# A change to a kernel

A Trainium2 kernel in Tile for eight cores. Each change is traced through the code before it is run; then its result is given, and at the end why.

## The inputs

From the reference program:

~~~python
kernel_name = 'mk_xattn_ffn_d1_seqx_r4_77a25b'
~~~

The reference program's inputs, by name, type and shape, before any split over the cores:

~~~text
x: bfloat16 [4, 1024, 256]
ctx_1024: bfloat16 [4, 154, 256]
L0_xattn_ln_m_g: bfloat16 [256]
L0_xattn_ln_m_b: bfloat16 [256]
L0_xattn_ln_l_g: bfloat16 [256]
L0_xattn_ln_l_b: bfloat16 [256]
L0_xattn_Wq: bfloat16 [256, 1024]
L0_xattn_Wkv: bfloat16 [256, 2048]
L0_xattn_Wout: bfloat16 [1024, 256]
L0_ffn_Wg: bfloat16 [256, 8]
L0_ffn_bg: bfloat16 [8]
L0_ffn_W1: bfloat16 [8, 256, 1024]
L0_ffn_b1: bfloat16 [8, 1024]
L0_ffn_W2: bfloat16 [8, 1024, 256]
L0_ffn_b2: bfloat16 [8, 256]
~~~

## The kernel

This version passes the check below.

~~~python
from contextlib import ExitStack
from concourse import mybir, bass
from concourse.replica_groups import get_cc_xor_peer_info
F32 = mybir.dt.float32
BF = mybir.dt.bfloat16
I32 = mybir.dt.int32
AF = mybir.ActivationFunctionType
ALU = mybir.AluOpType
AX = mybir.AxisListType
R_MAX, R_MIN = 1e25, 1e-30
def input_shard_spec():
    return {
        "x": (("core_a", "core_b"), None, None),
        "ctx_1024": (("core_a", "core_b"), None, None),
    }
def exact(tc, ins, xown, gbf, idn, wg, bgr, pri, w1, w2, b1f, fin):
    nc = tc.nc
    x, ctx = ins["x"], ins["ctx_1024"]
    EPS = 1e-5
    KS = [128] * 9 + [26]
    with (
        tc.sbuf_pool(name="ec", bufs=1) as cp,
        tc.sbuf_pool(name="ew", bufs=1) as wp,
        tc.psum_pool(name="es", bufs=1) as ps,
        tc.psum_pool(name="eg", bufs=2) as pg,
    ):
        src = cp.tile([128, 10, 256], BF, name="src")
        nc.vector.memset(src[:, 9, :], 0.0)
        nc.sync.dma_start(out=src[:, 0:8, :], in_=x[0].rearrange("(t p) d -> p t d", p=128))
        nc.sync.dma_start(out=src[:, 8, :], in_=ctx[0, 0:128, :])
        nc.sync.dma_start(out=src[0:26, 9, :], in_=ctx[0, 128:154, :])
        wq = cp.tile([128, 2, 1024], BF, name="wq")
        nc.sync.dma_start(out=wq[:], in_=ins["L0_xattn_Wq"].rearrange("(k p) n -> p k n", p=128))
        wkv = cp.tile([128, 2, 2048], BF, name="wkv")
        nc.sync.dma_start(out=wkv[:], in_=ins["L0_xattn_Wkv"].rearrange("(k p) n -> p k n", p=128))
        wo = cp.tile([128, 8, 256], BF, name="wo")
        nc.sync.dma_start(out=wo[:], in_=ins["L0_xattn_Wout"].rearrange("(j p) n -> p j n", p=128))
        b2 = cp.tile([8, 256], BF, name="b2")
        nc.sync.dma_start(out=b2[:], in_=ins["L0_ffn_b2"][:, :])
        def norms(n, get, dst, a, b, nm):
            mv = cp.tile([128, n, 2], F32, name=nm + "v")
            r = cp.tile([128, n], F32, name=nm + "r")
            for t in range(n):
                st = wp.tile([128, 6], F32, name="st")
                nc.vector.bn_stats(out=st[:], in_=get(t))
                nc.vector.bn_aggr(out=mv[:, t, :], in_=st[:])
            nc.gpsimd.tensor_scalar(out=r[:], in0=mv[:, :, 1], scalar1=a, scalar2=b, op0=ALU.mult, op1=ALU.add)
            nc.scalar.activation(r[:], r[:], AF.Sqrt)
            nc.vector.reciprocal(r[:], r[:])
            for t in range(n):
                nc.gpsimd.tensor_scalar(out=dst[:, t, :], in0=get(t), scalar1=mv[:, t, 0:1], scalar2=r[:, t:t + 1], op0=ALU.subtract, op1=ALU.mult)
        latT = cp.tile([128, 2, 1280], BF, name="latT")
        ownT = cp.tile([128, 2, 512], BF, name="ownT")
        xh = cp.tile([128, 12, 256], BF, name="xh")
        ch = cp.tile([128, 2, 256], BF, name="ch")
        norms(12, lambda t: src[:, t, :] if t < 8 else xown[:, t - 8, :], xh, 1.0 + EPS, EPS * EPS, "nx")
        norms(2, lambda t: src[:, 8 + t, :], ch, 1.0, EPS, "nc")
        for t in range(14):
            hat = xh[:, t, :] if t < 12 else ch[:, t - 12, :]
            dst, c0 = (ownT, (t - 8) * 128) if 8 <= t < 12 else (latT, (t if t < 8 else t - 4) * 128)
            g = pg.tile([128, 2, 128], BF, name="g")
            gi = 0 if t < 12 else 2
            for k in range(2):
                nc.tensor.transpose(g[:, k, :], hat[:, k * 128:(k + 1) * 128], idn[:])
                nc.scalar.activation(dst[:, k, c0:c0 + 128], g[:, k, :], AF.Identity, bias=gbf[:, gi + 1, k:k + 1], scale=gbf[:, gi, k:k + 1])
        OT = cp.tile([128, 8, 512], BF, name="OT")
        for j in range(8):
            KT = wp.tile([128, 1178], BF, name="KT")
            QT = wp.tile([128, 512], BF, name="QT")
            V = wp.tile([128, 10, 128], BF, name="V")
            for c0, n in ((0, 512), (512, 512), (1024, 154)):
                g = pg.tile([128, 512], F32, name="g")
                for k in range(2):
                    nc.tensor.matmul(g[:, 0:n], wkv[:, k, j * 128:(j + 1) * 128], latT[:, k, c0:c0 + n], start=(k == 0), stop=(k == 1))
                nc.scalar.copy(KT[:, c0:c0 + n], g[:, 0:n])
            g = pg.tile([128, 512], F32, name="g")
            for k in range(2):
                nc.tensor.matmul(g[:], wq[:, k, j * 128:(j + 1) * 128], ownT[:, k, :], start=(k == 0), stop=(k == 1))
            nc.scalar.copy(QT[:], g[:])
            for t0, n in ((0, 4), (4, 4), (8, 2)):
                g = pg.tile([128, 4, 128], F32, name="g")
                for t in range(n):
                    for k in range(2):
                        nc.tensor.matmul(g[:, t, :], latT[:, k, (t0 + t) * 128:(t0 + t + 1) * 128], wkv[:, k, 1024 + j * 128:1024 + (j + 1) * 128], start=(k == 0), stop=(k == 1))
                nc.scalar.copy(V[:, t0:t0 + n, :], g[:, 0:n, :])
            Or = wp.tile([128, 4, 2, 64], F32, name="Or")
            sm = wp.tile([128, 4, 2, 1], F32, name="sm")
            for i in range(2):
                hs = slice(64 * i, 64 * i + 64)
                for q in range(4):
                    S = ps.tile([128, 1178], F32, name="S")
                    for c0, n in ((0, 512), (512, 512), (1024, 154)):
                        nc.tensor.matmul(S[:, c0:c0 + n], QT[hs, q * 128:(q + 1) * 128], KT[hs, c0:c0 + n], start=True, stop=True)
                    Sb = wp.tile([128, 1178], F32, name="Sb", bufs=1)
                    nc.scalar.copy(Sb[:], S[:])
                    m = wp.tile([128, 1], F32, name="m")
                    nc.vector.reduce_max(m[:], Sb[:], axis=AX.X)
                    nc.gpsimd.tensor_scalar(out=m[:], in0=m[:], scalar1=-0.125, scalar2=None, op0=ALU.mult)
                    P = wp.tile([128, 1178], BF, name="P")
                    nc.scalar.activation(P[:], Sb[:], AF.Exp, bias=m[:], scale=0.125, accum_out=sm[:, q, i, :])
                    T = ps.tile([128, 10, 128], BF, name="T")
                    PT = wp.tile([128, 10, 128], BF, name="PT")
                    for t in range(10):
                        nc.tensor.transpose(T[0:KS[t], t, :], P[:, t * 128:t * 128 + KS[t]], idn[:])
                    nc.scalar.copy(PT[:, 0:9, :], T[:, 0:9, :])
                    nc.scalar.copy(PT[0:26, 9, :], T[0:26, 9, :])
                    O = ps.tile([128, 64], F32, name="O")
                    for t in range(10):
                        nc.tensor.matmul(O[:], PT[0:KS[t], t, :], V[0:KS[t], t, hs], start=(t == 0), stop=(t == 9))
                    nc.scalar.copy(Or[:, q, i, :], O[:])
            On = wp.tile([128, 4, 2, 64], BF, name="On")
            nc.vector.reciprocal(sm[:], sm[:])
            nc.gpsimd.tensor_tensor(On[:], Or[:], sm[:].to_broadcast([128, 4, 2, 64]), op=ALU.mult)
            g = pg.tile([128, 512], BF, name="g")
            for q in range(4):
                nc.tensor.transpose(g[:, q * 128:(q + 1) * 128], On[:, q].rearrange("p a b -> p (a b)"), idn[:])
            nc.scalar.copy(OT[:, j, :], g[:])
        x1 = cp.tile([128, 4, 256], F32, name="x1")
        def add(q, g, scale):
            y = wp.tile([128, 256], F32, name="y")
            nc.scalar.activation(y[:], g[:], AF.Copy, scale=scale)
            nc.gpsimd.tensor_tensor(x1[:, q, :], y[:], x1[:, q, :], op=ALU.add)
        nc.gpsimd.tensor_copy(x1[:], xown[:])
        for q in range(4):
            g = pg.tile([128, 256], F32, name="g")
            for j in range(8):
                nc.tensor.matmul(g[:], OT[:, j, q * 128:(q + 1) * 128], wo[:, j, :], start=(j == 0), stop=(j == 7))
            add(q, g, 1.0)
        xn = cp.tile([128, 4, 256], BF, name="xn")
        norms(4, lambda t: x1[:, t, :], xn, 1.0, EPS, "nz")
        xnT = cp.tile([128, 2, 512], BF, name="xnT")
        for k in range(2):
            g = pg.tile([128, 512], BF, name="g")
            for t in range(4):
                nc.tensor.transpose(g[:, t * 128:(t + 1) * 128], xn[:, t, k * 128:(k + 1) * 128], idn[:])
            nc.scalar.copy(xnT[:, k, :], g[:])
        ones = cp.tile([1, 128], BF, name="ones")
        nc.vector.memset(ones[:], 1.0)
        g = pg.tile([128, 4, 8], F32, name="g")
        for t in range(4):
            nc.tensor.matmul(g[:, t, :], ones[:], bgr[:], start=True, stop=False)
            for k in range(2):
                nc.tensor.matmul(g[:, t, :], xnT[:, k, t * 128:(t + 1) * 128], wg[:, k, :], start=False, stop=(k == 1))
        mx = cp.tile([128, 4, 1], F32, name="mx")
        lg = cp.tile([128, 4, 8], F32, name="lg")
        oh = cp.tile([128, 4, 8], F32, name="oh")
        ex = cp.tile([128, 4, 8], F32, name="ex")
        wt = cp.tile([128, 4, 1], F32, name="wt")
        nc.vector.reduce_max(mx[:], g[:], axis=AX.X)
        nc.vector.tensor_tensor(lg[:], g[:], mx[:].to_broadcast([128, 4, 8]), op=ALU.subtract)
        nc.scalar.activation(ex[:], lg[:], AF.Exp)
        nc.vector.reduce_sum(wt[:], ex[:], axis=AX.X)
        nc.vector.reciprocal(wt[:], wt[:])
        nc.vector.scalar_tensor_tensor(out=oh[:], in0=lg[:], scalar=0.0, in1=pri[:], op0=ALU.is_ge, op1=ALU.mult)
        nc.vector.reduce_max(mx[:], oh[:], axis=AX.X)
        nc.vector.tensor_tensor(oh[:], pri[:], mx[:].to_broadcast([128, 4, 8]), op=ALU.is_equal)
        ohb = cp.tile([128, 4, 8], BF, name="ohb")
        nc.vector.tensor_copy(ohb[:], oh[:])
        nc.vector.tensor_tensor(oh[:], oh[:], wt[:].to_broadcast([128, 4, 8]), op=ALU.mult)
        g = pg.tile([8, 512], BF, name="g")
        for t in range(4):
            nc.tensor.transpose(g[0:8, t * 128:(t + 1) * 128], ohb[:, t, :], idn[:])
        ohT = cp.tile([8, 512], BF, name="ohT")
        nc.vector.tensor_copy(ohT[:], g[:])
        for q in range(4):
            g = pg.tile([128, 256], F32, name="g")
            nc.tensor.matmul(g[:], ohT[:, q * 128:(q + 1) * 128], b2[:], start=True, stop=True)
            add(q, g, wt[:, q, :])
        for e in range(8):
            hT = wp.tile([128, 8, 512], BF, name="hT")
            for c in range(8):
                g = pg.tile([128, 512], F32, name="g")
                for k in range(2):
                    nc.tensor.matmul(g[:], w1[:, e, k, c * 128:(c + 1) * 128], xnT[:, k, :], start=(k == 0), stop=(k == 1))
                nc.scalar.activation(hT[:, c, :], g[:], AF.Silu, bias=b1f[:, e, c:c + 1])
            for q in range(4):
                g = pg.tile([128, 256], F32, name="g")
                for c in range(8):
                    nc.tensor.matmul(g[:], hT[:, c, q * 128:(q + 1) * 128], w2[:, e, c, :], start=(c == 0), stop=(c == 7))
                add(q, g, oh[:, q, e:e + 1])
        nc.gpsimd.tensor_copy(fin[:], x1[:])
def kernel(tc, ins, outs):
    nc = tc.nc
    out = outs[0][:, :, :].flatten_outer_dims()
    x, ctx = ins["x"], ins["ctx_1024"]
    with (
        tc.sbuf_pool(name="const", bufs=1) as cp,
        tc.sbuf_pool(name="work", bufs=2) as wp,
        ExitStack() as att,
    ):
        ppool = att.enter_context(tc.sbuf_pool(name="pp", bufs=4))
        ap = att.enter_context(tc.sbuf_pool(name="ap", bufs=1))
        ps = att.enter_context(tc.psum_pool(name="ps", bufs=2))
        po = att.enter_context(tc.psum_pool(name="po", bufs=1))
        pg = att.enter_context(tc.psum_pool(name="pg", bufs=2))
        def load(eng, shape, src, nm, pool=None):
            t = (pool or cp).tile(shape, BF, name=nm)
            eng.dma_start(out=t[:], in_=src)
            return t
        xs = ap.tile([128, 8, 256], BF, name="xs")
        for g in range(2):
            nc.sync.dma_start(out=xs[:, g * 4:g * 4 + 4, :], in_=x[0, g * 512:(g + 1) * 512, :].rearrange("(t p) d -> p t d", p=128))
        one = cp.tile([128, 1], F32, name="one")
        nc.vector.memset(one[:], 1.0)
        dmy = cp.tile([128, 1], F32, name="dmy")
        gb = cp.tile([128, 4, 2], BF, name="gb")
        cs = ap.tile([128, 2, 256], BF, name="cs")
        nc.scalar.dma_start(out=cs[:, 0, :], in_=ctx[0, 0:128, :])
        nc.scalar.dma_start(out=cs[0:26, 1, :], in_=ctx[0, 128:154, :])
        nc.scalar.preload_act_table_set("natural_log_exp_and_others")
        nc.scalar.activation(dmy[:], one[:], AF.Exp)
        for i, nm in enumerate(("ln_l_g", "ln_l_b", "ln_m_g", "ln_m_b")):
            eng = nc.sync if i < 2 else nc.scalar
            eng.dma_start(out=gb[:, i, :], in_=ins["L0_xattn_" + nm].rearrange("(k p) -> p k", p=128))
        pid = nc.sync.partition_id()
        own0 = nc.sync.snap((pid % 2) * 512)
        wkv = ins["L0_xattn_Wkv"].rearrange("(k p) n -> p k n", p=128)
        wk = load(nc.sync, [128, 2, 512], wkv[:, :, bass.ds(own0, 512)], "wk", ap)
        wq = load(nc.sync, [128, 2, 512], ins["L0_xattn_Wq"].rearrange("(k p) n -> p k n", p=128)[:, :, bass.ds(own0, 512)], "wq", ap)
        wv = load(nc.sync, [128, 2, 512], wkv[:, :, bass.ds(nc.sync.snap(own0 + 1024), 512)], "wv", ap)
        xown = load(nc.sync, [128, 4, 256], x[0, bass.ds(own0, 512), :].rearrange("(t p) d -> p t d", p=128), "xown")
        wo = load(nc.sync, [128, 4, 256], ins["L0_xattn_Wout"][bass.ds(own0, 512), :].rearrange("(j p) n -> p j n", p=128), "wo")
        wg = load(nc.sync, [128, 2, 8], ins["L0_ffn_Wg"].rearrange("(k p) n -> p k n", p=128), "wg")
        bgr = load(nc.sync, [1, 8], ins["L0_ffn_bg"][None, :], "bgr")
        b2 = load(nc.sync, [128, 8, 2], ins["L0_ffn_b2"].rearrange("e (c p) -> p e c", p=128), "b2")
        b1 = load(nc.sync, [128, 8, 8], ins["L0_ffn_b1"].rearrange("e (c p) -> p e c", p=128), "b1")
        b1z = cp.tile([128, 1024], BF, name="b1z")
        nc.gpsimd.memset(b1z[:], 0.0)
        nc.sync.dma_start(out=b1z[0:8, :], in_=ins["L0_ffn_b1"][:, :])
        b1f = cp.tile([128, 8, 8], F32, name="b1f")
        b2f = cp.tile([128, 8, 2], F32, name="b2f")
        w1 = cp.tile([128, 8, 2, 1024], BF, name="w1")
        w2 = cp.tile([128, 8, 8, 256], BF, name="w2")
        for e in range(8):
            nc.sync.dma_start(out=w1[:, e, :, :], in_=ins["L0_ffn_W1"][e].rearrange("(k p) n -> p k n", p=128))
            nc.sync.dma_start(out=w2[:, e, :, :], in_=ins["L0_ffn_W2"][e].rearrange("(k p) n -> p k n", p=128))
        EPS = 1e-5
        wz = cp.tile([128, 512], BF, name="wz")
        nc.vector.memset(wz[:], 0.0)
        def warm(pool, name, n, rhs=None, lhsT=None):
            z = pool.tile([128, 512], F32, name=name)
            lhsT = wz[:, 0:128] if lhsT is None else lhsT
            for _ in range(n):
                nc.tensor.matmul(z[0:lhsT.shape[1], :], lhsT, wz[:] if rhs is None else rhs, start=True, stop=True)
        warm(pg, "g", 12)
        idn = cp.tile([128, 128], BF, name="idn")
        nc.gpsimd.memset(idn[:], 0.0)
        nc.gpsimd.affine_select(out=idn[:], in_=idn[:], pattern=[[-1, 128]], compare_op=ALU.not_equal, fill=1.0, base=0, channel_multiplier=1)
        allf = cp.tile([128, 4, 8, 256], BF, name="allf")
        latT = ap.tile([128, 2, 1184], BF, name="latT")
        nc.gpsimd.memset(latT[:, :, 1178:1184], 0.0)
        V = ap.tile([128, 9, 8, 65], BF, name="V")
        Vt = ap.tile([128, 2, 2, 65], BF, name="Vt")
        mv = cp.tile([128, 10, 2], F32, name="mv")
        nc.vector.memset(mv[:, 8:10, :], 1.0)
        sd = cp.tile([128, 10], F32, name="sd")
        rs = cp.tile([128, 10], F32, name="rs")
        nmx = cp.tile([128, 10], F32, name="nmx")
        xh = ap.tile([128, 10, 256], BF, name="xh")
        gbf = cp.tile([128, 4, 2], F32, name="gbf")
        XA, XB = 1.0 + EPS, EPS * EPS
        eps = cp.tile([128, 2], F32, name="eps")
        nc.vector.memset(eps[:, 0:1], EPS)
        nc.vector.memset(eps[:, 1:2], XB)
        def lnT(t0, n, col, gi, parts):
            for t in range(t0, t0 + n):
                p = parts[t - t0]
                src = xs[:, t, :] if t < 8 else cs[0:p, t - 8, :]
                if t in (1, 5):
                    nc.scalar.activation(xh[0:p, t, :], src, AF.Identity, bias=nmx[0:p, t:t + 1], scale=rs[0:p, t:t + 1])
                    continue
                nc.vector.tensor_scalar(out=xh[0:p, t, :], in0=src, scalar1=mv[0:p, t, 0:1], scalar2=rs[0:p, t:t + 1], op0=ALU.subtract, op1=ALU.mult)
            w = sum(parts)
            tp = pg.tile([128, 2, 512], BF, name="g")
            for k in range(2):
                c = 0
                for t in range(t0, t0 + n):
                    p = parts[t - t0]
                    nc.tensor.transpose(tp[:, k, c:c + p], xh[0:p, t, k * 128:(k + 1) * 128], idn[0:p, 0:p])
                    c += p
            if t0 < 8:
                nc.scalar.activation(latT[:, 0, col:col + w], tp[:, 0, 0:w], AF.Identity, bias=gbf[:, gi + 1, 0:1], scale=gbf[:, gi, 0:1])
            for k in range(t0 < 8, 2):
                nc.vector.tensor_scalar(out=latT[:, k, col:col + w], in0=tp[:, k, 0:w], scalar1=gbf[:, gi, k:k + 1], scalar2=gbf[:, gi + 1, k:k + 1], op0=ALU.mult, op1=ALU.add)
        plan = {}
        def at(b, j, t, fn, *a):
            plan.setdefault((b, j, t), []).append(lambda: fn(*a))
        QT = [ap.tile([128, 2, 512], BF, name=f"QT{j}") for j in range(4)]
        KT = [ap.tile([128, 1184], BF, name=f"KT{j}") for j in range(4)]
        KP = []
        def kproj(j, c0, n, ev=None):
            g = pg.tile([128, 512], F32, name="g")
            for k in range(2):
                nc.tensor.matmul(g[:, 0:n], wk[:, k, j * 128:(j + 1) * 128], latT[:, k, c0:c0 + n], start=(k == 0), stop=(k == 1))
            if ev == 3:
                KP.append(g)
            elif ev is None:
                nc.vector.tensor_copy(KT[j][:, c0:c0 + n], g[:, 0:n])
            else:
                nc.scalar.copy(KT[j][:, c0:c0 + n], g[:, 0:n])
        def qproj(j, b):
            g = pg.tile([128, 512], F32, name="g")
            for k in range(2):
                nc.tensor.matmul(g[:], wq[:, k, j * 128:(j + 1) * 128], latT[:, k, bass.ds(own_pe if b else oth_pe, 512)], start=(k == 0), stop=(k == 1))
            nc.vector.tensor_copy(QT[j][:, b, :], g[:])
        def vproj(j, t0, n):
            g = pg.tile([128, 2, 128], F32, name="g")
            for t in range(n):
                for k in range(2):
                    nc.tensor.matmul(g[:, t, :], latT[:, k, (t0 + t) * 128:(t0 + t) * 128 + 128], wv[:, k, j * 128:(j + 1) * 128], start=(k == 0), stop=(k == 1))
            nc.vector.tensor_copy(V[:, t0:t0 + n, 2 * j:2 * j + 2, 0:64], g[:, 0:n, :].rearrange("p t (a b) -> p t a b", a=2))
        def vtail(h):
            g = pg.tile([128, 128], F32, name="g")
            for c in range(4):
                j = 2 * h + c // 2
                for k in range(2):
                    nc.tensor.matmul(g[32 * c:32 * c + 32, :], latT[:, k, 1152:1184], wv[:, k, j * 128:(j + 1) * 128], start=(k == 0), stop=(k == 1), skip_group_check=True, tile_position=(0, 32 * c))
            nc.vector.tensor_copy(Vt[:, h, :, 0:64], g[:].rearrange("p (a b) -> p a b", a=2))
        def hat(t):
            if t in (1, 5):
                nc.scalar.activation(xh[:, t, :], xs[:, t, :], AF.Identity, bias=nmx[:, t:t + 1], scale=rs[:, t:t + 1])
            else:
                nc.vector.tensor_scalar(out=xh[:, t, :], in0=xs[:, t, :], scalar1=mv[:, t, 0:1], scalar2=rs[:, t:t + 1], op0=ALU.subtract, op1=ALU.mult)
        def xT(g):
            tp = [ps.tile([128, 512], BF, name="S") for _ in range(2)]
            for t in (0, 2, 1, 3):
                for k in range(2):
                    nc.tensor.transpose(tp[k][:, t * 128:(t + 1) * 128], xh[:, g * 4 + t, k * 128:(k + 1) * 128], idn[:])
            return tp
        def evT(g, tp, k):
            dst = latT[:, k, g * 512:(g + 1) * 512]
            if k:
                nc.vector.tensor_scalar(out=dst, in0=tp[1][:], scalar1=gbf[:, 0, 1:2], scalar2=gbf[:, 1, 1:2], op0=ALU.mult, op1=ALU.add)
            else:
                nc.scalar.activation(dst, tp[0][:], AF.Identity, bias=gbf[:, 1, 0:1], scale=gbf[:, 0, 0:1])
        def rstd(c0, n):
            x = c0 < 8
            nc.scalar.activation(sd[:, c0:c0 + n], mv[:, c0:c0 + n, 1], AF.Ln, scale=XA if x else 1.0, bias=eps[:, 1:2] if x else eps[:, 0:1])
            nc.scalar.activation(rs[:, c0:c0 + n], sd[:, c0:c0 + n], AF.Exp, scale=-0.5)
        def rmean(c0, n):
            nc.vector.scalar_tensor_tensor(out=nmx[:, c0:c0 + n], in0=mv[:, c0:c0 + n, 0], scalar=-1.0, in1=rs[:, c0:c0 + n], op0=ALU.mult, op1=ALU.mult)
        def vfirst(t):
            z = pg.tile([128, 8, 64], F32, name="g")
            for k in range(2):
                nc.tensor.matmul(z[:], latT[:, k, t * 128:(t + 1) * 128], wv[:, k, :], start=(k == 0), stop=(k == 1))
            if t:
                nc.vector.tensor_copy(V[:, t, :, 0:64], z[:])
            else:
                nc.scalar.copy(V[:, t, :, 0:64], z[:])
        order = ExitStack()
        order.enter_context(tc.manual_schedule(engines={mybir.EngineType.PE, mybir.EngineType.DVE, mybir.EngineType.Activation}))
        ST = {}
        def bs(t):
            ST[t] = wp.tile([128, 6], F32, name="st", bufs=4)
            p = 26 if t == 9 else 128
            nc.vector.bn_stats(out=ST[t][0:p, :], in_=xs[:, t, :] if t < 8 else cs[0:p, t - 8, :])
        def ba(t):
            p = 26 if t == 9 else 128
            nc.vector.bn_aggr(out=mv[0:p, t, :], in_=ST[t][0:p, :])
        bs(0)
        for t in range(1, 5):
            bs(t)
            ba(t - 1)
        rstd(0, 4)
        nc.vector.tensor_copy(gbf[:], gb[:])
        bs(5)
        ba(4)
        rmean(0, 4)
        for t in (0, 1, 2, 3):
            hat(t)
        tp0 = xT(0)
        own_pe = nc.tensor.snap(nc.tensor.partition_id() % 2 * 512)
        oth_pe = nc.tensor.snap(512 - own_pe)
        oth_q = [oth_pe, nc.tensor.snap(oth_pe + 256)]
        evT(0, tp0, 0)
        bs(6)
        ba(5)
        evT(0, tp0, 1)
        bs(7)
        ba(6)
        ba(7)
        kproj(0, 0, 512, 3)
        rstd(4, 4)
        rmean(4, 4)
        for t in (5, 4, 6, 7):
            hat(t)
        vfirst(0)
        tp1 = xT(1)
        warm(pg, "g", 3)
        bs(8)
        bs(9)
        evT(1, tp1, 0)
        evT(1, tp1, 1)
        nc.scalar.copy(KT[0][:, 0:512], KP[0][:])
        qh = [po.tile([128, 256], F32, name=f"O{i}") for i in range(2)]
        for i in range(2):
            for k in range(2):
                nc.tensor.matmul(qh[i][:], wq[:, k, 0:128], latT[:, k, bass.ds(oth_q[i], 256)], start=(k == 0), stop=(k == 1))
        ba(8)
        ba(9)
        nc.vector.tensor_copy(QT[0][:, 0, 0:256], qh[0][:])
        nc.scalar.copy(QT[0][:, 0, 256:512], qh[1][:])
        rstd(8, 2)
        at(0, 0, 1, vfirst, 3)
        at(0, 0, 1, lnT, 8, 2, 1024, 2, [128, 26])
        nc.gpsimd.memset(V[:, :, :, 64:65], 1.0)
        nc.gpsimd.memset(Vt[:, :, :, 64:65], 1.0)
        nc.gpsimd.tensor_copy(b1f[:], b1[:])
        nc.gpsimd.tensor_copy(b2f[:], b2[:])
        pri = cp.tile([128, 4, 8], F32, name="pri")
        for e in range(8):
            nc.gpsimd.memset(pri[:, :, e:e + 1], float(8 - e))
        onb = cp.tile([128, 128], BF, name="onb")
        nc.gpsimd.memset(onb[:], 1.0)
        tri = cp.tile([128, 128], BF, name="tri")
        nc.gpsimd.memset(tri[:], 1.0)
        nc.gpsimd.affine_select(out=tri[:], in_=tri[:], pattern=[[1, 128]], compare_op=ALU.is_gt, fill=0.0, base=0, channel_multiplier=-1)
        iof = cp.tile([128, 512], mybir.dt.float16, name="iof")
        nc.gpsimd.iota(iof[:], pattern=[[1, 512]], base=0, channel_multiplier=0, allow_small_or_imprecise_dtypes=True)
        xsT = cp.tile([128, 2, 1024], BF, name="xsT")
        nc.gpsimd.memset(xsT[:, :, 512:1024], 0.0)
        ye = [cp.tile([128, 2, 512], BF, name=f"ye{i}") for i in range(2)]
        for i in range(2):
            nc.gpsimd.memset(ye[i][:], 0.0)
        OT = [[ap.tile([128, 512], BF, name=f"OT{b}{j}") for j in range(4)] for b in range(2)]
        send = ap.tile([128, 1028], BF, name="send")
        sendp = send[:, 0:1024].rearrange("p (t d) -> p t d", t=4)
        recv = ap.tile([128, 1028], BF, name="recv")
        recvp = recv[:, 0:1024].rearrange("p (t d) -> p t d", t=4)
        R = cp.tile([128, 2, 8, 4], F32, name="R")
        lim = cp.tile([128, 2, 2], F32, name="lim")
        x1 = cp.tile([128, 4, 256], F32, name="x1")
        def finT(b, j, On):
            g = pg.tile([128, 512], BF, name="g")
            for q in range(4):
                nc.tensor.transpose(g[:, q * 128:(q + 1) * 128], On[:, q, :], idn[:])
            nc.vector.tensor_copy(OT[b][j][:], g[:])
        def wout(b, hf, js, fn):
            g = pg.tile([128, 2, 256], F32, name="g")
            for qq in range(2):
                q = hf * 2 + qq
                for j in js:
                    nc.tensor.matmul(g[:, qq, :], OT[b][j][:, q * 128:(q + 1) * 128], wo[:, j, :], start=(j == js[0]), stop=(j == js[-1]))
            fn(slice(hf * 2, hf * 2 + 2), g)
        part = ap.tile([128, 4, 256], F32, name="part")
        def to_part(hs, g):
            nc.vector.tensor_copy(part[:, hs, :], g[:])
        def to_send(hs, g):
            nc.vector.tensor_tensor(sendp[:, hs, :], g[:], part[:, hs, :], op=ALU.add)
        W = []
        def pre(hf):
            if not hf:
                W.extend([pg.tile([128, 2, 256], F32, name="g") for _ in range(2)])
            for qq in range(2):
                q = hf * 2 + qq
                nc.tensor.matmul(W[hf][:, qq, :], idn[:], xown[:, q, :], start=(qq == 0), stop=False, skip_group_check=True)
                for j in range(3):
                    nc.tensor.matmul(W[hf][:, qq, :], OT[1][j][:, q * 128:(q + 1) * 128], wo[:, j, :], start=False, stop=False, skip_group_check=True)
        def limits(b):
            v = R[:, b].rearrange("p a b -> p (a b)")
            nc.vector.tensor_reduce(out=lim[:, b, 0:1], in_=v, axis=AX.X, op=ALU.max)
            nc.vector.tensor_reduce(out=lim[:, b, 1:2], in_=v, axis=AX.X, op=ALU.min)
        cb = cp.tile([128, 2, 4, 8], F32, name="cb")
        def gate_rows():
            g = pg.tile([128, 2, 4, 8], F32, name="g")
            for k in range(2):
                nc.tensor.matmul(g[:, 0], onb[:], wg[:, k:k + 1, :].to_broadcast([128, 4, 8]), start=(k == 0), stop=(k == 1))
            nc.tensor.matmul(g[:, 1], onb[0:1, :], bgr[:].unsqueeze(1).to_broadcast([1, 4, 8]), start=True, stop=True)
            nc.vector.tensor_copy(cb[:], g[:])
        def exchange():
            limits(0)
            nc.vector.memset(send[:, 1026:1028], 0.0)
            nc.vector.tensor_copy(send[:, 1024:1026], lim[:, 0, :])
            with tc.collective(replica_groups=[list(range(8))], shared_outs=[recv[:]], sems=1) as cc:
                for arm in tc.SwitchCoreId([mybir.EngineType.Pool]):
                    to = get_cc_xor_peer_info(arm.logical, 1, node_id_4=arm.node_id_4)
                    cc.remote_dma(recv[:], send[:], remote_sem=cc.sems[0], pid=to.peer_pid, routing_id=to.peer_routing_id, dma_engine_mask=to.peer_dma_mask)
                    back = get_cc_xor_peer_info(arm.logical ^ 1, 1, node_id_4=arm.node_id_4)
                    cc.wait_inc(cc.sems[0], back.peer_dma_mask.bit_count(), acquire=[recv[:]])
        vgroups = [(4, 2), (6, 2), (8, 1)]
        for n, (t0, w) in enumerate(vgroups):
            at(0, 0, 2 * n + 1, vproj, 0, t0, w)
        at(0, 0, 2, kproj, 0, 1024, 160)
        at(0, 0, 3, kproj, 1, 1024, 160)
        at(0, 0, 4, qproj, 0, 1)
        at(0, 0, 5, qproj, 1, 0)
        at(0, 0, 6, qproj, 1, 1)
        at(0, 0, 7, vtail, 0)
        for j in range(1, 4):
            for n, (t0, w) in enumerate(vgroups):
                at(1, j - 1, n + 4, vproj, j, t0, w)
            at(1, j - 1, 0, kproj, j, 512, 512)
        at(1, 0, 2, kproj, 1, 0, 512)
        at(0, 1, 2, qproj, 2, 0)
        at(0, 1, 4, kproj, 2, 1024, 160)
        at(0, 1, 5, qproj, 2, 1)
        at(0, 1, 7, kproj, 2, 0, 512)
        at(0, 2, 2, qproj, 3, 0)
        at(0, 2, 3, kproj, 3, 1024, 160)
        at(0, 2, 5, qproj, 3, 1)
        at(0, 2, 6, vtail, 1)
        at(0, 2, 8, kproj, 3, 0, 512)
        for hf in range(2):
            at(0, 3, 3 + 3 * hf, wout, 0, hf, [0, 1, 2], to_part)
            at(1, 3, 2, wout, 0, hf, [3], to_send)
            at(1, 3, 4 + 2 * hf, pre, hf)
        at(1, 3, 2, exchange)
        at(0, 3, 7, gate_rows)
        units = []
        for j in range(4):
            for b in range(2):
                units += [(b, j, t) for t in range(9)]
                if j % 2 == 0 and b == 0:
                    units.append((b, j, 9))
        St, Pt, Oa = {}, {}, {}
        def emit_s(u):
            b, j, t = u
            S = ps.tile([128, 2, 512], F32, name="S")
            St[u] = S
            if t < 9:
                for i in range(2):
                    nc.tensor.matmul(S[:, i, :], KT[j][64 * i:64 * i + 64, t * 128:t * 128 + 128], QT[j][64 * i:64 * i + 64, b, :], start=True, stop=True)
            else:
                for c in range(4):
                    jj, bb = j + c // 2, c % 2
                    for i in range(2):
                        nc.tensor.matmul(S[32 * c:32 * c + 32, i, :], KT[jj][64 * i:64 * i + 64, 1152:1184], QT[jj][64 * i:64 * i + 64, bb, :], start=True, stop=True, skip_group_check=True, tile_position=(64 * i, 32 * c))
        def av(b, j, t, P):
            O = Oa[(b, j)]
            c = 2 * (j % 2) + b
            for i in range(2):
                for q in range(4):
                    if t < 9:
                        nc.tensor.matmul(O[i][:, q, :], P[:, i, q * 128:(q + 1) * 128], V[:, t, 2 * j + i, :], start=(t == 0 and q == 0), stop=False, skip_group_check=True)
                    else:
                        nc.tensor.matmul(O[i][:, q, :], P[32 * c:32 * c + 26, i, q * 128:(q + 1) * 128], Vt[32 * c:32 * c + 26, j // 2, i, :], start=False, stop=(q == 3), skip_group_check=True, tile_position=(32 * c, 0))
        vfirst(1)
        emit_s(units[0])
        emit_s(units[1])
        kproj(0, 512, 512)
        vfirst(2)
        for n, u in enumerate(units):
            b, j, t = u
            if t < 9:
                P = ppool.tile([128, 2, 512], BF, name="P")
            else:
                P = wp.tile([128, 2, 512], BF, name="Pt")
                Pt[j // 2] = P
            nc.scalar.activation(P[:], St[u][:], AF.Exp, scale=0.125)
            if n + 2 < len(units):
                emit_s(units[n + 2])
            if t == 0:
                Oa[(b, j)] = [po.tile([128, 4, 65], F32, name=f"O{i}") for i in range(2)]
            if t == 0 and n:
                late = P
            elif t < 9:
                if t == 1 and n > 1:
                    av(b, j, 0, late)
                av(b, j, t, P)
            if (t == 8 and (j % 2 or b)) or t == 9:
                av(b, j, 9, Pt[j // 2])
                O = Oa[(b, j)]
                On = wp.tile([128, 4, 128], BF, name="On")
                if (b, j) == (1, 3):
                    break
                for i in range(2):
                    r = R[:, b, 2 * j + i, :].unsqueeze(2)
                    nc.vector.reciprocal(r, O[i][:, :, 64:65])
                    nc.vector.tensor_tensor(On[:, :, i * 64:(i + 1) * 64], O[i][:, :, 0:64], r.to_broadcast([128, 4, 64]), op=ALU.mult)
                nb, nj = (1, j) if b == 0 else (0, j + 1)
                plan.setdefault((nb, nj, 1), []).insert(0, lambda b=b, j=j, On=On: finT(b, j, On))
            for fn in plan.get(u, []):
                fn()
            if n == 0:
                order.close()
        mv2 = cp.tile([128, 4, 2], F32, name="mv2")
        sd2 = cp.tile([128, 4, 1], F32, name="sd2")
        lnv = cp.tile([128, 4, 1], F32, name="lnv")
        r2 = cp.tile([128, 4, 1], F32, name="r2")
        nm2 = cp.tile([128, 4, 1], F32, name="nm2")
        x1b = cp.tile([128, 4, 256], BF, name="x1b")
        xn = cp.tile([128, 4, 256], BF, name="xn")
        xT2 = cp.tile([128, 2, 2, 256], BF, name="xT2")
        mc = cp.tile([128, 4, 8], F32, name="mc")
        off = cp.tile([128, 4, 8], F32, name="off")
        lg = cp.tile([128, 4, 8], F32, name="lg")
        mx = cp.tile([128, 4, 1], F32, name="mx")
        oh = cp.tile([128, 4, 8], F32, name="oh")
        el = cp.tile([128, 4, 8], F32, name="el")
        ex = cp.tile([128, 4, 8], F32, name="ex")
        mp8 = cp.tile([128, 4, 1], F32, name="mp8")
        ohl = cp.tile([128, 4, 2, 8], BF, name="ohl")
        cs2 = cp.tile([128, 4, 8], F32, name="cs2")
        pos = cp.tile([128, 4, 1], F32, name="pos")
        G = cp.tile([128, 4, 512], BF, name="G")
        ci = cp.tile([1, 16], I32, name="ci")
        out_hi = cp.tile([128, 2], F32, name="out_hi")
        out_lo = cp.tile([128, 2], F32, name="out_lo")
        badv = cp.tile([128, 2], BF, name="badv")
        bad = cp.tile([1, 1], I32, name="bad")
        nbs = cp.tile([1, 1], F32, name="nbs")
        se = cp.tile([128, 4, 1], F32, name="se")
        wt = cp.tile([128, 4, 1], F32, name="wt")
        with tc.manual_schedule(engines={mybir.EngineType.PE, mybir.EngineType.DVE, mybir.EngineType.Activation}):
            for i in range(2):
                nc.vector.reciprocal(R[:, 1, 6 + i, :].unsqueeze(2), O[i][:, :, 64:65])
            nc.vector.tensor_tensor(On[:, :, 0:64], O[0][:, :, 0:64], R[:, 1, 6, :].unsqueeze(2).to_broadcast([128, 4, 64]), op=ALU.mult)
            for q in (0, 2):
                nc.vector.tensor_tensor(On[:, q:q + 2, 64:128], O[1][:, q:q + 2, 0:64], R[:, 1, 7, q:q + 2].unsqueeze(2).to_broadcast([128, 2, 64]), op=ALU.mult)
            tr = [ps.tile([128, 256], BF, name="S") for _ in range(2)]
            for q in range(4):
                nc.tensor.transpose(tr[q // 2][:, q % 2 * 128:q % 2 * 128 + 128], On[:, q, :], idn[:])
            nc.vector.tensor_copy(OT[1][3][:, 0:256], tr[0][:])
            nc.scalar.copy(OT[1][3][:, 256:512], tr[1][:])
            for q in range(4):
                nc.tensor.matmul(W[q // 2][:, q % 2, :], idn[:], recvp[:, q, :], start=False, stop=False, skip_group_check=True)
            for q in range(4):
                nc.tensor.matmul(W[q // 2][:, q % 2, :], OT[1][3][:, q * 128:(q + 1) * 128], wo[:, 3, :], start=False, stop=(q % 2 == 1), skip_group_check=True)
            warm(po, "O0", 3)
            st2 = [wp.tile([128, 6], F32, name="st", bufs=4) for _ in range(4)]
            def bs2(t):
                nc.vector.bn_stats(out=st2[t][:], in_=W[t // 2][:, t % 2, :])
            def ba2(t):
                nc.vector.bn_aggr(out=mv2[:, t, :], in_=st2[t][:])
            bs2(0)
            bs2(1)
            ba2(0)
            nc.scalar.copy(x1b[:, 2:4, :], W[1][:])
            nc.scalar.copy(x1b[:, 0:2, :], W[0][:])
            bs2(2)
            ba2(1)
            bs2(3)
            ba2(2)
            ba2(3)
            tg = {}
            for hf in (1, 0):
                tg[hf] = ps.tile([128, 2, 256], BF, name="S")
                for k in range(2):
                    for q in range(2):
                        nc.tensor.transpose(tg[hf][:, k, q * 128:(q + 1) * 128], x1b[:, hf * 2 + q, k * 128:(k + 1) * 128], idn[:])
            nc.scalar.copy(xT2[:, 1], tg[1][:])
            nc.scalar.activation(lnv[:], mv2[:, :, 1:2], AF.Ln, bias=eps[:, 0:1])
            nc.scalar.activation(r2[:], lnv[:], AF.Exp, scale=-0.5)
            nc.scalar.activation(sd2[:], lnv[:], AF.Exp, scale=0.5)
            nc.vector.tensor_tensor(mc[:], cb[:, 0], mv2[:, :, 0:1].to_broadcast([128, 4, 8]), op=ALU.mult)
            nc.vector.scalar_tensor_tensor(out=nm2[:], in0=mv2[:, :, 0:1], scalar=-1.0, in1=r2[:], op0=ALU.mult, op1=ALU.mult)
            nc.vector.tensor_copy(xT2[:, 0], tg[0][:])
            warm(po, "O0", 1)
            lgp = po.tile([128, 4, 8], F32, name="O1")
            for t in (2, 3, 0, 1):
                for k in range(2):
                    nc.tensor.matmul(lgp[:, t, :], xT2[:, t // 2, k, t % 2 * 128:t % 2 * 128 + 128], wg[:, k, :], start=(k == 0), stop=(k == 1))
            warm(po, "O0", 5)
            nc.scalar.copy(x1[:, 0:2, :], W[0][:])
            for t in (2, 3):
                nc.scalar.activation(xn[:, t, :], W[1][:, t - 2, :], AF.Identity, bias=nm2[:, t, :], scale=r2[:, t, :])
            nc.scalar.copy(x1[:, 2:4, :], W[1][:])
            nc.vector.tensor_tensor(off[:], cb[:, 1], sd2[:].to_broadcast([128, 4, 8]), op=ALU.mult)
            nc.vector.tensor_tensor(off[:], off[:], mc[:], op=ALU.subtract)
            for t in range(2):
                nc.gpsimd.tensor_scalar(out=xn[:, t, :], in0=x1[:, t, :], scalar1=mv2[:, t, 0:1], scalar2=r2[:, t, :], op0=ALU.subtract, op1=ALU.mult)
            nc.vector.tensor_tensor(lg[:], lgp[:], off[:], op=ALU.add)
            nc.vector.reduce_max(mx[:], lg[:], axis=AX.X)
            nc.vector.tensor_tensor(lg[:], lg[:], mx[:].to_broadcast([128, 4, 8]), op=ALU.subtract)
            nc.vector.scalar_tensor_tensor(out=oh[:], in0=lg[:], scalar=0.0, in1=pri[:], op0=ALU.is_ge, op1=ALU.mult)
            nc.vector.tensor_tensor(el[:], lg[:], r2[:].to_broadcast([128, 4, 8]), op=ALU.mult)
            nc.vector.reduce_max(mp8[:], oh[:], axis=AX.X)
            nc.scalar.activation(ex[:], el[:], AF.Exp)
            nc.scalar.activation(dmy[:], ex[:, 0, 0:1], AF.Silu)
            nc.vector.tensor_tensor(ohl[:, :, 0, :], pri[:], mp8[:].to_broadcast([128, 4, 8]), op=ALU.is_equal)
            nc.vector.tensor_tensor(ohl[:, :, 1, :], pri[:], mp8[:].to_broadcast([128, 4, 8]), op=ALU.is_lt)
            cum = ps.tile([128, 4, 8], F32, name="S")
            nc.tensor.matmul(cum[:], tri[:], ohl[:, :, 0, :], start=True, stop=False, skip_group_check=True)
            for t in range(3):
                nc.tensor.matmul(cum[:, t + 1:4, :], onb[:], ohl[:, t, 0:1, :].to_broadcast([128, 3 - t, 8]), start=False, stop=False, skip_group_check=True)
            for t in range(4):
                nc.tensor.matmul(cum[:], onb[:], ohl[:, t, 1:2, :].to_broadcast([128, 4, 8]), start=False, stop=(t == 3), skip_group_check=True)
            cnt = ps.tile([1, 16], F32, name="S")
            for t in range(4):
                nc.tensor.matmul(cnt[:], onb[:, 0:1], ohl[:, t, :, :].rearrange("p a b -> p (a b)"), start=(t == 0), stop=(t == 3))
            warm(po, "O0", 2)
            nc.vector.tensor_tensor(cs2[:], ohl[:, :, 0, :], cum[:], op=ALU.mult)
            nc.vector.tensor_scalar(out=ci[:, 0:8], in0=cnt[:, 0:8], scalar1=64.0, scalar2=None, op0=ALU.max)
            nc.vector.reduce_sum(pos[:], cs2[:], axis=AX.X)
            nc.vector.tensor_copy(ci[:, 8:16], cnt[:, 8:16])
            for t in range(4):
                nc.vector.tensor_scalar(out=G[:, t, :], in0=iof[:], scalar1=pos[:, t, :], scalar2=None, op0=ALU.is_equal)
            limits(1)
            nc.vector.tensor_copy(lim[:, 0, :], recv[:, 1024:1026])
            nc.vector.tensor_scalar(out=out_hi[:], in0=lim[:, :, 0], scalar1=R_MAX, scalar2=None, op0=ALU.is_gt)
            nc.vector.tensor_scalar(out=out_lo[:], in0=lim[:, :, 1], scalar1=R_MIN, scalar2=None, op0=ALU.is_lt)
            nc.vector.tensor_tensor(badv[:], out_hi[:], out_lo[:], op=ALU.add)
            gk = ps.tile([128, 512], F32, name="S")
            for t in range(4):
                nc.tensor.matmul(gk[:], xn[:, t, 0:128], G[:, t, :], start=(t == 0), stop=(t == 3))
            nc.scalar.copy(xsT[:, 0, 0:512], gk[:])
            gh = [ps.tile([128, 256], F32, name="S"), po.tile([128, 256], F32, name="O0")]
            for c in range(2):
                for t in range(4):
                    nc.tensor.matmul(gh[c][:], xn[:, t, 128:256], G[:, t, c * 256:(c + 1) * 256], start=(t == 0), stop=(t == 3))
            nbad = po.tile([1, 2], F32, name="O1")
            nc.tensor.matmul(nbad[:], onb[:, 0:1], badv[:], start=True, stop=True)
            nc.vector.tensor_copy(xsT[:, 1, 0:256], gh[0][:])
            nc.scalar.copy(xsT[:, 1, 256:512], gh[1][:])
            nc.vector.reduce_sum(se[:], ex[:], axis=AX.X)
            nc.vector.reciprocal(wt[:], se[:])
            nc.vector.reduce_sum(nbs[:], nbad[:], axis=AX.X)
            nc.vector.tensor_copy(bad[:], nbs[:])
        WHY = "a count of 0/1 rows over this core's 512 tokens lies in [0, 512]"
        def regs(eng, c0, lo):
            return nc.values_load_multi_w_load_instructions(ci[0:1, c0:c0 + 8], engines=[eng], min_val=lo, max_val=512, skip_runtime_bounds_check_because=WHY)[1]
        n_pe = regs(mybir.EngineType.PE, 0, 64)
        n_act = regs(mybir.EngineType.Activation, 0, 64)
        n_dve = regs(mybir.EngineType.DVE, 0, 64)
        s_pool = regs(mybir.EngineType.Pool, 8, 0)
        s_dve = regs(mybir.EngineType.DVE, 8, 0)
        att.close()
        mo = att.enter_context(tc.sbuf_pool(name="mo", bufs=1))
        mp = att.enter_context(tc.sbuf_pool(name="mp", bufs=2))
        hp = att.enter_context(tc.psum_pool(name="hp", bufs=2))
        yp = att.enter_context(tc.psum_pool(name="yp", bufs=1))
        gp = att.enter_context(tc.psum_pool(name="gp", bufs=2))
        yT = mo.tile([128, 2, 1024], BF, name="yT")
        GT = mo.tile([128, 4, 512], BF, name="GT")
        for e in range(0, 8, 4):
            four = range(e, e + 4)
            nc.tensor.move_shape([nc.tensor.shape_register(i) for i in four], [[(1, n_pe[i])] for i in four])
            nc.tensor.move_shape([nc.tensor.shape_register(8 + i) for i in four], [[(0, n_pe[i])] for i in four])
            nc.scalar.move_shape([nc.scalar.shape_register(i) for i in four], [[(1, n_act[i]), (512, 2)] for i in four])
            nc.vector.move_shape([nc.vector.shape_register(i) for i in four], [[(1, n_dve[i])] for i in four])
        def ffn1(e):
            if e:
                xe = mp.tile([128, 2, 512], BF, name="xe", bufs=3)
                if e == 1:
                    nc.vector.tensor_copy(xe[:], xsT[:, :, bass.ds(s_dve[e], 512)])
                else:
                    nc.gpsimd.tensor_copy(xe[:], xsT[:, :, bass.ds(s_pool[e], 512)])
            else:
                xe = xsT[:, :, 0:512]
            rp, rb, ra = nc.tensor.shape_register(e), nc.tensor.shape_register(8 + e), nc.scalar.shape_register(e)
            hT = mp.tile([128, 8, 512], BF, name="hT")
            def up(c0):
                for c in range(c0, c0 + 4, 2):
                    g = hp.tile([128, 2, 512], F32, name="h")
                    for cc in range(2):
                        cols = slice((c + cc) * 128, (c + cc + 1) * 128)
                        for k in range(2):
                            nc.tensor.matmul(g[:, cc, :].shape_from_register(rp), w1[:, e, k, cols], xe[:, k, :].shape_from_register(rp), start=(k == 0), stop=False)
                        nc.tensor.matmul(g[:, cc, :].shape_from_register(rp), b1z[:, cols], idn[:, e:e + 1].to_broadcast([128, 512]).shape_from_register(rb), start=False, stop=True)
                    nc.scalar.activation(hT[:, c:c + 2, :].shape_from_register(ra), g[:].shape_from_register(ra), AF.Silu)
            return hT, rp, up
        def ffn2(e, hT, rp):
            rv = nc.vector.shape_register(e)
            for k in range(2):
                y = yp.tile([128, 512], F32, name=f"y{k}")
                for c in range(8):
                    nc.tensor.matmul(y[:].shape_from_register(rp), w2[:, e, c, k * 128:(k + 1) * 128], hT[:, c, :].shape_from_register(rp), start=(c == 0), stop=(c == 7))
                nc.vector.tensor_scalar(out=ye[e % 2][:, k, :].shape_from_register(rv), in0=y[:].shape_from_register(rv), scalar1=b2f[:, e, k:k + 1], scalar2=None, op0=ALU.add)
            nc.vector.tensor_copy(yT[:, :, bass.ds(s_dve[e], 512)], ye[e % 2][:])
            if e < 4:
                g = gp.tile([128, 512], BF, name="gt")
                for t in range(4):
                    nc.tensor.transpose(g[:, t * 128:(t + 1) * 128], G[:, t, e * 128:(e + 1) * 128], idn[:])
                nc.vector.tensor_copy(GT[:, e, :], g[:])
        nxt = ffn1(0)
        nxt[2](0)
        nxt[2](4)
        for e in range(8):
            cur = nxt
            if e < 7:
                nxt = ffn1(e + 1)
                nxt[2](0)
            ffn2(e, *cur[:2])
            if e < 7:
                nxt[2](4)
        warm(yp, "y0", 1, rhs=ye[1][:, 1, :])
        ys = mo.tile([128, 4, 256], BF, name="ys")
        for hf in range(2):
            g = gp.tile([128, 2, 2, 128], BF, name="gt")
            for q in range(2):
                for k in range(2):
                    c0 = (hf * 2 + q) * 128
                    nc.tensor.transpose(g[:, q, k, :], yT[:, k, c0:c0 + 128], idn[:])
            if hf:
                nc.vector.tensor_copy(ys[:, hf * 2:hf * 2 + 2, :], g[:].rearrange("p a b c -> p a (b c)"))
            else:
                nc.scalar.copy(ys[:, hf * 2:hf * 2 + 2, :], g[:].rearrange("p a b c -> p a (b c)"))
        fin = cp.tile([128, 4, 256], BF, name="fin")
        warm(yp, "y1", 2, rhs=yT[:, 1, 0:512])
        for t in range(4):
            g = (gp if t % 2 else hp).tile([128, 256], F32, name="gt" if t % 2 else "h")
            for q in range(4):
                nc.tensor.matmul(g[:], GT[:, q, t * 128:(t + 1) * 128], ys[:, q, :], start=(q == 0), stop=(q == 3))
            nc.vector.scalar_tensor_tensor(out=fin[:, t, :], in0=g[:], scalar=wt[:, t, :], in1=x1[:, t, :], op0=ALU.mult, op1=ALU.add)
        att.close()
        nbad_r = nc.values_load(bad[0:1, 0:1], min_val=0, max_val=512, skip_runtime_bounds_check_because="a sum of 0/1/2 over 256 values lies in [0, 512]")
        with tc.collective(replica_groups=[list(range(8))], shared_outs=[allf[:]], sems=4, stream="gather") as cc:
            with tc.If(nbad_r > 0):
                exact(tc, ins, xown, gbf, idn, wg, bgr, pri, w1, w2, b1f, fin)
            for arm in tc.SwitchCoreId([mybir.EngineType.Pool, mybir.EngineType.SP]):
                rank = arm.logical % 8
                if rank == 0:
                    cc.wait_entry_barrier(synchronizes=[allf[:]])
                    n = sum(get_cc_xor_peer_info(arm.logical + r, r, node_id_4=arm.node_id_4).peer_dma_mask.bit_count() for r in range(1, 8))
                    for t in range(4):
                        nc.sync.dma_start(out=out[t * 128:(t + 1) * 128, :], in_=fin[:, t, :])
                        cc.wait_inc(cc.sems[t], n, acquire=[allf[:, t]])
                        nc.sync.dma_start(out=out.rearrange("(r t p) d -> t p r d", t=4, p=128)[t][:, 1:8, :], in_=allf[:, t, 1:8])
                else:
                    to = get_cc_xor_peer_info(arm.logical, rank, node_id_4=arm.node_id_4)
                    for t in range(4):
                        cc.remote_dma(allf[:, t, rank], fin[:, t, :], remote_sem=cc.sems[t], pid=to.peer_pid, routing_id=to.peer_routing_id, dma_engine_mask=to.peer_dma_mask)
~~~

## The check

Each version is built for the chip and then run in the instruction-level simulator with its race detector on. The run must end, and the outputs must be finite and agree with the reference within bounds. A version can fail by a data race, a semaphore race, a deadlock, NaN or inf, wrong values, a read of memory that it has not written, or a refusal by the build. The simulator fills memory that was never written with NaN and refuses most reads of bytes that still belong to an earlier tile. Tile gives a tile its slot at its first write; tiles of one tag take their slots in the order in which the code first writes them, while other ready work may be reordered; a deadlock over slots is found when the kernel is built.

## Change 1, to the kernel above

~~~diff
--- before.py
+++ after.py
@@ -528,11 +528,14 @@
         def av(b, j, t, P):
             O = Oa[(b, j)]
             c = 2 * (j % 2) + b
-            for i in range(2):
-                for q in range(4):
-                    if t < 9:
-                        nc.tensor.matmul(O[i][:, q, :], P[:, i, q * 128:(q + 1) * 128], V[:, t, 2 * j + i, :], start=(t == 0 and q == 0), stop=False, skip_group_check=True)
-                    else:
+            for q in range(4):
+                if t < 9:
+                    for h in range(2):
+                        for g in range(2):
+                            i, r = g ^ h, slice(64 * g, 64 * g + 64)
+                            nc.tensor.matmul(O[i][:, q, :], P[r, i, q * 128:(q + 1) * 128], V[r, t, 2 * j + i, :], start=(t == 0 and q == 0 and h == 0), stop=False, skip_group_check=True)
+                else:
+                    for i in range(2):
                         nc.tensor.matmul(O[i][:, q, :], P[32 * c:32 * c + 26, i, q * 128:(q + 1) * 128], Vt[32 * c:32 * c + 26, j // 2, i, :], start=False, stop=(q == 3), skip_group_check=True, tile_position=(32 * c, 0))
         vfirst(1)
         emit_s(units[0])
~~~

### Trace

1. The diff has one hunk, in `av(b, j, t, P)`.
 - Loop order: `for i … for q` becomes `for q` outermost.
 - For `t < 9`, each K=128 matmul becomes two K=64 matmuls on partitions `r = slice(64 * g, 64 * g + 64)`, with output index `i = g ^ h`.
 - `start` becomes `t == 0 and q == 0 and h == 0`.
 - For `t == 9` the matmul is textually the same, with `i` now inside `q`.
 - Touched: PSUM tiles `O[0]` and `O[1]` (pool `po`, tags `O0`, `O1`), and SBUF reads of `P` and `V`. No tag, shape, semaphore or pool size changes.

2. Names and shapes. `g`, `h`, `i` and `r` are locals of `av`; `c`, `O`, `P` and `t` are still bound. `P[r, i, q*128:(q+1)*128]` is [64, 128] stationary, and `V[r, t, 2*j+i, :]` is [64, 65] moving. Both start at partition 0 or 64, so they agree on the row tile. The Trainium skill allows row tiles to start at 0/32/64/96, and `emit_s` already slices `KT[j][64 * i:64 * i + 64, …]` without a `tile_position`. Operands are legal.

3. Who writes the bytes read? All 128 partitions of `P` come from `nc.scalar.activation(P[:], St[u][:], AF.Exp, scale=0.125)`. `V` columns 0 to 63 come from `vfirst` and `vproj`, and column 64 from `nc.gpsimd.memset(V[:, :, :, 64:65], 1.0)`. Halving the partitions names no byte that the full read did not name, so nothing is newly unwritten.

4. Does the sum cover every term once? For one (t, q), the sequence is:
 - M1: h=0, g=0, i=0, rows 0–63 into `O[0]`;
 - M2: h=0, g=1, i=1, rows 64–127 into `O[1]`;
 - M3: h=1, g=0, i=1, rows 0–63 into `O[1]`;
 - M4: h=1, g=1, i=0, rows 64–127 into `O[0]`.
 `O[0]` receives M1 and M4, `O[1]` receives M2 and M3: both halves, once each. Arithmetically this equals the K=128 product.

5. Do the start flags clear a partial sum? At t=0, q=0, M1 starts bank `O[0]` and M2 starts bank `O[1]`. M3 and M4 have `start=False` and find the bits of columns 0–64 set, so they add. At q=1, M1 lands on columns 65–129, whose bits the start cleared, so it overwrites, and M4 adds. At a middle trip (t=4) nothing starts. At t=9, `stop=(q == 3)` ends each bank. In issue order the flags are sound: each [4, 65] fp32 tile is 1,040 bytes, one bank, with one start.

6. Is issue order enough between these matmuls? Before, every `t < 9` matmul occupied all four row groups, so consecutive ones shared the array rows. Now g=0 and g=1 occupy disjoint row groups. The Trainium skill's TensorE page gives such tiles as running concurrently, with starts about 4 ns apart. Its PSUM page says that different row tiles may not access one PSUM bank at the same time, that software must synchronise them, and that within one bank and quadrant they raise a collision or give silently wrong sums.

7. M1 beside M2: row tiles 0 and 64, banks `O[0]` and `O[1]`. Different banks, and the `g ^ h` pairing evidently serves this. This pair is clean.

8. M2 beside M3: row tile 64 into `O[1][:, q, :]`, then row tile 0 into `O[1][:, q, :]`. Bank, all quadrants and the very 65 columns coincide. What holds M3 back? Its row group is occupied by M1, not M2. M2 starts slightly after M1 and streams the same 65 columns, so M3 can begin when M1's streaming ends, with M2 still in flight. M3 must also add onto what M2 writes. No line between them waits.

9. Could completion order close this? The TensorE page reports matmuls starting and ending in program order in its traces. That orders the ends but does not keep two overlapping streams out of one bank, and the PSUM page says explicitly that the hardware does not prevent this case.

10. M4 to the next q's M1: row tile 64 into `O[0]` at columns 65q, then row tile 0 into `O[0]` at columns 65(q+1). Same bank, disjoint columns, different row tiles. Columns do not matter to a bank collision, so the question from step 8 returns and is again unanswered. It recurs at every q from 0 to 2, and from q=3 to whatever `av` follows directly.

11. Does Tile put a wait there? Two TensorE instructions touching one tensor in one bank get queue order only, which suffices except across row tiles. Here both row tiles share `O[i]`. There is no semaphore or manual dependency in `av`, and `skip_group_check=True` concerns accumulation groups only.

12. Comparison with neighbours. `emit_s` uses row tiles 64*i into `S[:, i, :]` of a [128, 2, 512] fp32 tile, so each row tile has its own 2 KiB bank, and its t=9 branch likewise keeps row tile i in bank i. That pattern does not cover the new one, which crosses tiles over banks.

13. The tail. At t=9 the rows are `32*c … 32*c+26`. After t=8 the last writes are M3 into `O[1]` (rows 0–63) and M4 into `O[0]` (rows 64–127). With c=0 the tail's first write to `O[0]` uses rows 0–31, disjoint from M4's. The earlier K=128 matmul overlapped every row tile, so this hand-over also became unordered.

14. Weighing. Operands, bytes, slots, sums and start flags hold, so no build refusal, NaN or unwritten read is in view. The fault is M2 against M3, present at the first `av` with t=0, q=0 and repeated for all units with `t < 9`: writes from two row tiles to one bank, ordered by nothing but the queue. A race detector that treats row tiles as concurrent should meet it first, as a PSUM conflict. Wrong sums would come only behind it. The remaining chance of a pass lies in the detector taking queue order as sufficient. The forecast is a data race.

Verdict before the run: it fails with a data race (chance of passing: 20 in 100).

### Result

The version failed with a data race.

~~~text
concourse.bass_interp.WorkerRaceCondition: Worker process crashed during simulation: 1 (exit code 1), 2 (exit code 1), 3 (exit code 1), 4 (exit code 1), 5 (exit code 1), 6 (exit code 1), 7 (exit code 1), 8 (exit code 1)
Worker 1 raised bass_rust.PsumBankConflict: PSUM bank conflict (core 0): PE WRITE(O1_377) and the earlier PE WRITE(O1_377) both use PSUM bank 5, partitions 0-31, and nothing orders them: the earlier instruction is PE instruction #106 and engine PE is only synchronized with PE instructions through #86. PSUM collision: two Tensor Engine matmuls from different row tiles (stationary operands at SBUF partitions 64 and 0, tiling mode 64x128) write the same PSUM bank quadrant (partitions 0-127 and 0-127) without ordering. The PE array runs different row tiles of one tiling mode concurrently; on trn2  [cut]
Prior Instruction I-379 :  PE Matmult out=[dt.float32@O1_377_set:[[260, 128], [1, 65]]] in=[dt.bfloat16@V_197_set+299585:[[4680, 64], [1, 65]], dt.bfloat16@P_371_set+66048:[[1024, 64], [1, 128]]] start_tensor_calc=True stop_tensor_calc=False tile_size=(64, 128) tile_position=(64, 0) ldweights=False  layer=timed_kernel
Current Instruction I-380 :  PE Matmult out=[dt.float32@O1_377_set:[[260, 128], [1, 65]]] in=[dt.bfloat16@V_197_set+65:[[4680, 64], [1, 65]], dt.bfloat16@P_371_set+512:[[1024, 64], [1, 128]]] start_tensor_calc=False stop_tensor_calc=False tile_size=(64, 128) tile_position=(0, 0) ldweights=False  layer=timed_kernel
Prior Instruction Traceback:
File "kernel.py", line 562, in kernel
av(b, j, t, P)
File "kernel.py", line 536, in av
nc.tensor.matmul(O[i][:, q, :], P[r, i, q * 128:(q + 1) * 128], V[r, t, 2 * j + i, :], start=(t == 0 and q == 0 and h == 0), stop=False, skip_group_check=True)
~~~

## Trying a fix

Step 8 found this fault: PE #106 (`I-379`) is M2, row tile 64, and `I-380` is M3, row tile 0, both in `O1_377`, bank 5. All eight PSUM banks are taken, so a repair needs a cross-engine wait or an explicit drain at every row-tile switch; step 10 needs it too.

~~~diff
--- before.py
+++ after.py
@@ -529,11 +529,19 @@
             O = Oa[(b, j)]
             c = 2 * (j % 2) + b
-            for q in range(4):
-                if t < 9:
-                    for h in range(2):
+            def fence():
+                for i in range(2):
+                    seen = wp.tile([128, 4, 1], F32, name="seen")
+                    nc.vector.tensor_copy(seen[:], O[i][:, :, 64:65])
+            if t < 9:
+                for n, h in enumerate((t % 2, 1 - t % 2)):
+                    if n:
+                        fence()
+                    for q in range(4):
                         for g in range(2):
                             i, r = g ^ h, slice(64 * g, 64 * g + 64)
-                            nc.tensor.matmul(O[i][:, q, :], P[r, i, q * 128:(q + 1) * 128], V[r, t, 2 * j + i, :], start=(t == 0 and q == 0 and h == 0), stop=False, skip_group_check=True)
-                else:
+                            nc.tensor.matmul(O[i][:, q, :], P[r, i, q * 128:(q + 1) * 128], V[r, t, 2 * j + i, :], start=(t == 0 and q == 0 and n == 0), stop=False, skip_group_check=True)
+            else:
+                fence()
+                for q in range(4):
                     for i in range(2):
                         nc.tensor.matmul(O[i][:, q, :], P[32 * c:32 * c + 26, i, q * 128:(q + 1) * 128], Vt[32 * c:32 * c + 26, j // 2, i, :], start=False, stop=(q == 3), skip_group_check=True, tile_position=(32 * c, 0))
~~~

Within a phase each bank now takes one row tile. The two reads in `fence` wait for that phase's writes, and the next phase's writes wait for the reads. The alternating order of `h` carries one assignment from one `t` into the next, so a single switch per `t` remains, and the tail has its own fence. No PSUM is added. The new risk is that the simulator refuses a read of an accumulation still open; `skip_group_check` makes that unlikely. Chance of passing: 77 in 100.

The patched version passed the check.

The run confirms that the `fence` reads order the row-tile switches for the detector and that reading these open sums, all written with `skip_group_check=True`, is accepted. The patch cures the fault and keeps the K=64 pairs, not run on a chip. It gives up overlap between PE phases at 72 switches and 8 tails. "needs a cross-engine wait" is too strong: unsplit K=128 products need none. The fence before the tail was not tested alone, so its need is not proven.

## Why change 1 failed

The Trainium skill's PSUM page gives the rule: different row tiles may not access one bank at the same time, and software must keep them apart. Before the change each `t < 9` product read `P[:, i, …]` and `V[:, t, …]`, K=128 over all four row groups, so no two of them came from different row tiles.

A chip would likely be harmed too: the skill gives measured error 1004 at four or more fp32 columns per matmul for two row tiles in one bank and quadrant, and here there are 65.

The trace in hindsight. Step 8 decided it. Step 11 rightly said that queue order does not suffice across row tiles; the result settles the doubt left in step 14, whether the detector would accept queue order.

Step 13 goes further than its evidence in "so this hand-over also became unordered": the message's rule is for row tiles of one tiling mode, and nothing shows that the tail's 26-row operands at `tile_position=(32 * c, 0)` run in the 64x128 mode. Its comparison of rows holds for c=0, the case it names. The patched version puts a `fence()` before the tail, so its pass does not show whether that hand-over needed one. Step 10's pair no longer occurs there, since within a phase each bank takes one row tile. No run shows either of them failing.

To carry over. When a matmul is split along its contraction into row tiles, check that writes to one PSUM bank and quadrant never come from different row tiles of one tiling mode without a wait between them; alternating banks inside a pair does not protect the boundary to the next pair.
